# A change to a kernel

A Trainium2 kernel in raw Bass. Each change is traced through the code before it is run; then its result is given, and at the end why.

## The inputs

The reference program's inputs, by name, type and shape:

~~~text
x: float32 [8, 512, 512]
ctx_768: float32 [8, 77, 384]
L0_xattn_ln1_w: float32 [512]
L0_xattn_ln1_b: float32 [512]
L0_xattn_ln2_w: float32 [384]
L0_xattn_ln2_b: float32 [384]
L0_xattn_ln3_w: float32 [512]
L0_xattn_ln3_b: float32 [512]
L0_xattn_Wq: float32 [512, 512]
L0_xattn_Wkv: float32 [384, 1024]
L0_xattn_Wproj: float32 [512, 512]
L0_xattn_bproj: float32 [512]
L0_xattn_W1: float32 [512, 2048]
L0_xattn_b1: float32 [2048]
L0_xattn_W2: float32 [2048, 512]
L0_xattn_b2: float32 [512]
L1_xattn_ln1_g: float32 [512]
L1_xattn_ln1_b: float32 [512]
L1_xattn_ln2_g: float32 [512]
L1_xattn_ln2_b: float32 [512]
L1_xattn_ln3_g: float32 [512]
L1_xattn_ln3_b: float32 [512]
L1_xattn_sa_wq: float32 [512, 512]
L1_xattn_sa_bq: float32 [512]
L1_xattn_sa_wk: float32 [512, 512]
L1_xattn_sa_bk: float32 [512]
L1_xattn_sa_wv: float32 [512, 512]
L1_xattn_sa_bv: float32 [512]
L1_xattn_sa_wo: float32 [512, 512]
L1_xattn_sa_bo: float32 [512]
L1_xattn_ca_wq: float32 [512, 512]
L1_xattn_ca_bq: float32 [512]
L1_xattn_ca_wk: float32 [512, 384]
L1_xattn_ca_bk: float32 [512]
L1_xattn_ca_wv: float32 [512, 384]
L1_xattn_ca_bv: float32 [512]
L1_xattn_ca_wo: float32 [512, 512]
L1_xattn_ca_bo: float32 [512]
L1_xattn_mlp_w1: float32 [2048, 512]
L1_xattn_mlp_b1: float32 [2048]
L1_xattn_mlp_w2: float32 [512, 2048]
L1_xattn_mlp_b2: float32 [512]
~~~

## The kernel

This version passes the check below. Parts that the changes do not touch are left out, as marked.

~~~python
from contextlib import ExitStack
import numpy as np
import concourse.bass as bass
from concourse import mybir
F32 = mybir.dt.float32
F32R = mybir.dt.float32r
ACT = mybir.ActivationFunctionType
ALU = mybir.AluOpType
AX = mybir.AxisListType
P = 128
B, S, D = 8, 512, 512
L, CTX = 77, 384
H, HD = 16, 32
HID = 4 * D
KT = D // P
CT = CTX // P
TT = S // P
G = H // 4
# ... lines 19 to 31 left out
    def __init__(self, sem, per, unit=1):
        self.sem, self.per, self.unit = sem, per, unit
    def at(self, b, k):
        return (b * self.per + k + 1) * self.unit
    def no(self, i):
        return (i + 1) * self.unit
class Names:
    pass
class Phase:
# ... lines 41 to 43 left out
    def end(self):
# ... lines 45 to 50 left out
    def events(self, name, per=1, unit=1):
        self.sems.append(self.nc.alloc_semaphore(f"{self.name}_{name}"))
        return Count(self.sems[-1], per, unit)
def exists(b):
    return 0 <= b < B
def f32(ap):
    return ap.bitcast(F32)
# ... lines 58 to 63 left out
def add_hi(nc, hi, bank, bias):
    if bias is None:
        return nc.scalar.activation(hi, bank, ACT.Copy)
    return nc.scalar.activation(hi, bank, ACT.Identity, bias=bias)
def add_lo(nc, lo, hi, bank, bias):
    if bias is None:
        return nc.vector.tensor_tensor(lo, bank, f32(hi), ALU.subtract)
    return nc.vector.scalar_tensor_tensor(lo, bank, bias, f32(hi), ALU.add, ALU.subtract)
def diagonal(ap):
    return bass.AP(ap.tensor, ap.offset, [list(ap.ap[0]), [P + HD, 4], [1, HD]])
def weight_staging(ph, slots, parts=1):
# ... lines 75 to 90 left out
        at = 0
# ... lines 92 to 98 left out
def weight_hi(nc, wt, i):
    _, hi, _, scale = wt.chunks[i]
    return nc.scalar.activation(hi, wt.slots[i % wt.ns][:, 0:hi.shape[1]], ACT.Copy, scale=scale)
def weight_lo(nc, wt, i):
    _, hi, lo, scale = wt.chunks[i]
    return nc.vector.scalar_tensor_tensor(lo, wt.slots[i % wt.ns][:, 0:hi.shape[1]], scale, f32(hi),
                                          ALU.mult, ALU.subtract)
def token_buffers(ph, w, b, pars=1, temps=2, residual=None):
# ... lines 107 to 111 left out
    x.bias = ph.sb("bias", [P, D])
# ... lines 113 to 169 left out
def feed_forward(nc, name, cst, x_in, x_out, ln_w, ln_b, w1, b1, w2, b2_row, x_plus=None, plus_row=None):
    with ExitStack() as ctx:
        ph = Phase(nc, ctx, name)
# ... lines 173 to 196 left out
        def _(sp):
            def pro():
# ... lines 199 to 201 left out
                sp.dma_start(x.bias[:, :], b2_row.partition_broadcast(P)).then_inc(x.bias_in.sem, x.bias_in.unit)
# ... lines 203 to 239 left out
        def _(pe):
            def T(n, c):
# ... lines 242 to 292 left out
        def _(act):
            def gelu(b, j):
# ... lines 295 to 311 left out
                nc.scalar.activation(gh[:, j % 2, :], gf[:, j % 2, :], ACT.Copy).then_inc(e_gh.sem, e_gh.unit)
# ... lines 313 to 342 left out
        def _(dve):
            def lo(b, j):
                if e_gh.at(b, j) > 0:
                    dve.wait_ge(e_gh.sem, e_gh.at(b, j))
                nc.vector.tensor_tensor(gl[:, j % 2, :], gf[:, j % 2, :], f32(gh[:, j % 2, :]), ALU.subtract)\
# ... lines 348 to 352 left out
            def stat(n, t):
                if x.full[t].at(n, 0 if n == 0 else -1) > 0:
                    dve.wait_ge(x.full[t].sem, x.full[t].at(n, 0 if n == 0 else -1))
                ln_stats(nc, x, t).then_inc(x.e_st.sem, x.e_st.unit)
# ... lines 357 to 361 left out
            def normalise(n):
                if x.e_rs.at(n, 0) > 0:
                    dve.wait_ge(x.e_rs.sem, x.e_rs.at(n, 0))
                for t in range(TT):
                    ln_normalise(nc, x, t).then_inc(x.e_xn.sem, x.e_xn.unit)
# ... lines 367 to 370 left out
            def pro():
                cst.wait_cols(dve)
                for t in range(TT):
                    stat(0, t)
                aggregate(0)
                normalise(0)
# ... lines 377 to 381 left out
            def body(b, par, last):
                for j in range(1, JT):
# ... lines 384 to 386 left out
                    if not last:
                        if 1 <= j < 5:
                            stat(b + 1, j - 1)
                        if j == 5:
                            aggregate(b + 1)
                        if j == 6:
                            normalise(b + 1)
# ... lines 394 to 407 left out
        def _(pool):
# ... lines 409 to 424 left out
            def body(b, par, last):
# ... lines 426 to 434 left out
                if x_plus is not None:
                    if b == 0:
                        pool.wait_ge(plus_in.sem, plus_in.no(0))
                    for t in range(TT):
# ... lines 439 to 441 left out
                        nc.gpsimd.tensor_tensor(xp[:, t % 2, :], x.xs[:, t, :], plus[:, :], ALU.add)\
                            .then_inc(e_xp.sem, e_xp.unit)
# ... lines 444 to 460 stand in the diff
        W = {n: (ph.sb(f"{n}h", [P, KT, D], F32R), ph.sb(f"{n}l", [P, KT, D], F32R)) for n in ("wq", "wk", "wv", "wo")}
        KD, KM = 3 * HD, 3 * HD + 2
        stack = {n: ph.sb(f"stack_{n}", [P, 8, S], F32R) for n in "qk"}
        parts = {n: ph.sb(f"parts_{n}", [P, 2, S], F32R) for n in "qk"}
        V = ph.sb("V", [P, TT, 2, D], F32R)
# ... lines 466 to 474 left out
        onorm = ph.sb("onorm", [P, S])
        lnb = ph.sb("lnb", [P, KT, 2], F32R)
        bias_sum = ph.sb("bias_sum", [P, 3, KT])
        badj = ph.sb("badj", [P, 3, KT])
        oTh, oTl = ph.sb("oTh", [P, G, S], F32R), ph.sb("oTl", [P, G, S], F32R)
# ... lines 480 to 488 left out
        pj = ph.banks("pj", 2)
        s_bank = ctx.enter_context(nc.psum_tensor(f"{name}_s", [P, 2, S], F32))
        st_bank = ctx.enter_context(nc.psum_tensor(f"{name}_st", [P, 2, S], F32))
# ... lines 492 to 509 stand in the diff
        e_badj = ph.events("bias_set")
        xs_full = [ph.events(f"xs_full{t}", 1, 16) for t in range(TT)]
# ... lines 512 to 526 left out
        e_st, e_ex = ph.events("st"), ph.events("ex")
        e_eh = {e: ph.events(f"eh_{e}") for e in ("act", "pool")}
        e_el = {e: ph.events(f"el_{e}") for e in ("dve", "pool")}
# ... lines 530 to 536 stand in the diff
            by = table[n % 8]
            return n // 8 * table.count(by) + table[:n % 8].count(by)
        def steps_of(b):
            return range(b * STEPS - (LEAD_S if b == 0 else 0), (b + 1) * STEPS)
        def qk_no(b, g, kind):
            return 2 * (b * G + g) + "qk".index(kind)
        def done(kind, b, i):
            return e_unit.no(product_no[kind, b, i])
        block = ctx.enter_context(nc.Block())
        @block.sync
        def _(sp):
            def stacks(n, group, pair):
                pset = 2 * group + pair
                full = e_stack[pset % 4].sem
                sp.wait_ge(e_qkl.sem, e_qkl.no(2 * group + "qk".index(n)))
                if group >= 2:
                    sp.wait_ge(e_st.sem, e_st.no(8 * (group - 2) + 4 * pair + 3))
                for j in range(2 * pair, 2 * pair + 2):
                    src = f32(parts[n][HD * j:HD * (j + 1), :, :])
                    dst = f32(stack[n][:, 4 * (group % 2) + j, :])
                    once, twice = (src[:, 0, :], src) if n == "k" else \
                        (src[:, 1, :], src[:, 0:1, :].broadcast_to([HD, 2, S]))
                    sp.dma_start(dst[0:2 * HD, :], twice).then_inc(full, 16)
                    sp.dma_start(dst[2 * HD:3 * HD, :], once).then_inc(full, 16)
            def m_rows(h):
                sp.wait_ge(e_mc.sem, e_mc.no(h))
                sp.dma_start(f32(stack["q"][KD:KM, h % 8, :].rearrange("a (t n) -> a t n", t=TT)),
                             f32(mT[:, :])).then_inc(e_m[h % 2].sem, 16)
            def line_up(h):
                sp.wait_ge(e_ob.sem, e_ob.no(h))
                if h % 4 == 0 and h > 0:
                    sp.wait_ge(e_on.sem, e_on.no(h // 4 - 1))
                sp.dma_start(OLN[HD * (h % 4):HD * (h % 4 + 1), :, :],
                             osb[:, :]).then_inc(e_oln.sem, e_oln.unit)
            def store(b, t):
                sp.wait_ge(e_res.sem, e_res.at(b, t))
                sp.dma_start(x_new[b, t], rx[:, t % 2, :]).then_inc(stored[t % 2].sem, 16)
            def load_residual(b, t):
                if b * TT + t >= 2:
                    sp.wait_ge(stored[t % 2].sem, stored[t % 2].no((b * TT + t) // 2 - 1))
                sp.dma_start(rx[:, t % 2, :], x_res[b, t]).then_inc(rx_full[t % 2].sem, 16)
            def load(b, t):
                if b > 0:
                    sp.wait_ge(e_tr.sem, e_tr.at(b - 1, KT - 1))
                sp.dma_start(xs[:, t, :], x_old[b, t]).then_inc(xs_full[t].sem, 16)
            for t in range(TT):
                load(0, t)
            load_weights(sp, wt, 0, CHUNKS)
            for t in range(TT):
                load(1, t)
            for t in range(2):
                load_residual(0, t)
            for g in range(2):
                for n in "qk":
                    for pair in range(2):
                        stacks(n, g, pair)
            for b in range(B):
                for n in steps_of(b):
# ... lines 595 to 618 stand in the diff
            for t in range(TT):
                store(B - 1, t)
                if t < 2:
                    load_residual(B - 1, t + 2)
            for i in range(2):
                sp.wait_ge(stored[i].sem, stored[i].no(B * TT // 2 - 1))
# ... lines 625 to 631 stand in the diff
                    pe.wait_ge(e_vl.sem, e_vl.no(b * TT + i))
                elif kind == "O":
                    pe.wait_ge(e_res.sem, e_res.at(b, i))
# ... lines 635 to 644 stand in the diff
                    for t in range(TT):
                        last = nc.tensor.transpose(bank[:, t * P:(t + 1) * P], xs[:, t, i * P:(i + 1) * P],
# ... lines 647 to 649 left out
                if kind in "qk":
# ... lines 651 to 654 left out
                    last = product(nc, bank[:, :], wh[:, c, gs], wl[:, c, gs], hTh[:, c, :], hTl[:, c, :],
                                   c == 0, c == KT - 1)
                elif kind == "V":
                    ts = slice(i * P, (i + 1) * P)
                    wh, wl = W["wv"]
                    last = product(nc, bank[:, :], hTh[:, c, ts], hTl[:, c, ts], wh[:, c, :], wl[:, c, :],
                                   c == 0, c == KT - 1)
                else:
                    if i == 0 and c == 0:
                        pe.wait_ge(e_ol.sem, e_ol.no(b * G + G - 1))
                    ts = slice(i * P, (i + 1) * P)
                    wh, wl = W["wo"]
                    last = product(nc, bank[:, :], oTh[:, c, ts], oTl[:, c, ts], wh[:, c, :], wl[:, c, :],
# ... lines 668 to 681 left out
            def scores_T(n):
# ... lines 683 to 687 left out
                elif n > 0:
# ... lines 689 to 696 left out
            def m_transposed(h):
# ... lines 698 to 700 left out
                elif h == 1:
# ... lines 702 to 704 left out
            def PV(n, low):
# ... lines 706 to 709 left out
                else:
                    by = EH_BY[n % 8]
                    pe.wait_ge(e_eh[by].sem, e_eh[by].no(kth(EH_BY, n)))
                    if n % STEPS == 1:
# ... lines 714 to 728 left out
            def bias_products(n, first, i):
                for g in range(G):
                    for c in range(KT):
                        pe.wait_ge(wt.lo.sem, wt.lo.at(first + c // 2, 0))
                        for part in range(2):
                            last = nc.tensor.matmul(s_bank[:, 0, 2 * (i * G + g):2 * (i * G + g) + 2],
                                                    W[n][part][:, c, g * P:(g + 1) * P], lnb[:, c, :],
                                                    start=i != 1 and g == 0 and c == 0 and part == 0,
                                                    stop=i != 0 and g == G - 1 and c == KT - 1 and part == 1)
# ... lines 738 to 741 left out
            for kind, i in SA_FIRST:
# ... lines 743 to 745 left out
                if kind == "V" and i == 0:
                    pe.wait_ge(e_bsum.sem, e_bsum.no(0))
                    bias_products("wv", 4, 2)
                for c in range(1 if kind == "T" else KT):
# ... lines 750 to 753 left out
            for b in range(B):
                for n in steps_of(b):
                    if 0 <= n + LEAD_T < PAIRS:
                        scores_T(n + LEAD_T)
                    if n + LEAD_S < PAIRS:
                        scores(n + LEAD_S)
                    for half in range(2):
                        if n >= 0:
                            for kind, ahead, i, c in halves[2 * (n % STEPS) + half]:
                                if exists(b + ahead):
                                    piece(kind, b + ahead, i, c)
                            PV(n, half == 1)
                        if half == 0 and n % 2 == 0 and 0 <= n + 6 < PAIRS:
                            m_transposed((n + 6) // 2)
            for t in range(TT):
                for c in range(KT):
                    piece("O", B - 1, t, c)
        @block.scalar
        def _(act):
            def e_hi(n):
# ... lines 774 to 776 left out
                nc.scalar.activation(Eh[:, n % 2, :], E[:, n % 2, :], ACT.Copy).then_inc(e_eh["act"].sem, 1)
# ... lines 778 to 785 left out
            def o_out(h):
                act.wait_ge(e_pv.sem, e_pv.no(2 * h + 1))
                if h > 0:
                    act.wait_ge(e_oln.sem, e_oln.no(h - 1))
                nc.scalar.activation(osb[:, :], o_bank[h % 2][0:KD, :], ACT.Copy).then_inc(e_ob.sem, e_ob.unit)
            def m_copy(h):
                act.wait_ge(e_mt.sem, e_mt.no(h))
                if h >= 1:
                    act.wait_ge(e_m[(h - 1) % 2].sem, e_m[(h - 1) % 2].no((h - 1) // 2))
                nc.scalar.activation(mT[:, :], st_bank[0:2 * TT, 0, 0:P], ACT.Copy)\
                    .then_inc(e_mc.sem, e_mc.unit)
            def o_hi(g):
# ... lines 798 to 810 stand in the diff
                        .then_inc(e_hh.sem, e_hh.unit)
                    return
                act.wait_ge(e_unit.sem, done(kind, b, i))
                if kind == "V":
                    if b > 0 and i == 0:
                        act.wait_ge(e_vst.sem, e_vst.at(b - 1, H))
                    add_hi(nc, V[:, i, 0, :], bank[:, :], None).then_inc(e_v.sem, e_v.unit)
                elif kind in "qk":
                    if b * G + i > 0:
                        for pset in (2 * (b * G + i) - 2, 2 * (b * G + i) - 1):
                            act.wait_ge(e_stack[pset % 4].sem, e_stack[pset % 4].no(pset // 4))
                    add_hi(nc, parts[kind][:, 0, :], bank[:, :], badj[:, "qk".index(kind), i:i + 1])\
                        .then_inc(e_qkh.sem, e_qkh.unit)
            def weights_hi(first, end):
                for i in range(first, end):
# ... lines 826 to 829 left out
            for kind, i in SA_FIRST:
                if kind == "q" and i == 0:
                    act.wait_ge(e_badj.sem, e_badj.no(1))
                if kind == "V" and i == 0:
                    weights_hi(QK_CHUNKS, CHUNKS)
                evacuate(kind, 0, i)
# ... lines 836 to 850 stand in the diff
                                evacuate(kind, b_of, i)
                    if n % 2 == 0 and 0 <= n + 6 < PAIRS:
                        m_copy((n + 6) // 2)
            o_out(HEADS - 1)
            o_hi(GROUPS - 1)
        @block.vector
        def _(dve):
# ... lines 858 to 864 left out
            def e_lo(n):
# ... lines 866 to 869 left out
                nc.vector.tensor_tensor(El[:, n % 2, :], E[:, n % 2, :], f32(Eh[:, n % 2, :]), ALU.subtract)\
                    .then_inc(e_el["dve"].sem, 1)
            def o_inverse(g, half):
# ... lines 873 to 883 stand in the diff
                                                   ALU.mult, ALU.subtract).then_inc(e_hl.sem, e_hl.unit)
                elif kind == "V":
                    dve.wait_ge(e_v.sem, e_v.no(b * TT + i))
                    add_lo(nc, V[:, i, 1, :], V[:, i, 0, :], bank[:, :], None).then_inc(e_vl.sem, e_vl.unit)
                elif kind == "O":
                    dve.wait_ge(rx_full[i % 2].sem, rx_full[i % 2].no((b * TT + i) // 2))
                    dve.wait_ge(e_unit.sem, done(kind, b, i))
                    nc.vector.tensor_tensor(rx[:, i % 2, :], bank[:, :], rx[:, i % 2, :], ALU.add)\
                        .then_inc(e_res.sem, e_res.unit)
                else:
                    dve.wait_ge(e_qkh.sem, e_qkh.no(qk_no(b, i, kind)))
                    add_lo(nc, parts[kind][:, 1, :], parts[kind][:, 0, :], bank[:, :],
                           badj[:, "qk".index(kind), i:i + 1]).then_inc(e_qkl.sem, e_qkl.unit)
            def stat(n, t):
                dve.wait_ge(xs_full[t].sem, xs_full[t].no(n))
                nc.vector.bn_stats(stats[:, t, :], xs[:, t, :]).then_inc(e_stat.sem, e_stat.unit)
# ... lines 900 to 903 left out
            def normalise(n, t):
                dve.wait_ge(e_rs.sem, e_rs.no(n))
                nc.vector.tensor_scalar(xs[:, t, :], xs[:, t, :], mv[:, t, 0:1], rs[:, t:t + 1],
                                        ALU.subtract, ALU.mult).then_inc(e_xn.sem, e_xn.unit)
            def bias_sums(i, first, end):
                dve.wait_ge(e_bias.sem, e_bias.no(i))
                nc.vector.reduce_sum(bias_sum[:, first:end, :],
                                     s_bank[:, 0, 2 * G * first:2 * G * end].rearrange("p (i g a) -> p i g a", g=G, a=2),
                                     AX.X).then_inc(e_bsum.sem, e_bsum.unit)
                dve.wait_ge(e_bsum.sem, e_bsum.no(i))
                if i == 0:
                    nc.vector.scalar_tensor_tensor(badj[:, 0, :], bq, SCALE, bias_sum[:, 0, :], ALU.mult, ALU.add)\
                        .then_inc(e_badj.sem, e_badj.unit)
                    nc.vector.tensor_tensor(badj[:, 1, :], bkv[:, 0:KT], bias_sum[:, 1, :], ALU.add)\
                        .then_inc(e_badj.sem, e_badj.unit)
                else:
                    nc.vector.tensor_tensor(badj[:, 2, :], bkv[:, KT:2 * KT], bias_sum[:, 2, :], ALU.add)\
                        .then_inc(e_badj.sem, e_badj.unit)
            def weights_lo(first, end):
                for i in range(first, end):
# ... lines 924 to 928 left out
            nc.vector.tensor_tensor(lnb[:, :, 1], ln_b, f32(lnb[:, :, 0]), ALU.subtract).then_inc(e_lnb.sem, 1)
            for t in range(TT):
                stat(0, t)
            aggregate(0)
            for t in range(TT):
                normalise(0, t)
            weights_lo(0, QK_CHUNKS)
            for kind, i in SA_FIRST:
# ... lines 937 to 939 left out
                if kind == "V" and i == 0:
# ... lines 941 to 943 left out
            for t in range(TT):
                stat(1, t)
            aggregate(1)
            for t in range(TT):
                normalise(1, t)
            for b in range(B):
                for n in steps_of(b):
                    s = n % STEPS
                    if n % 8 == 2 and n >= 10:
# ... lines 953 to 961 stand in the diff
                        o_inverse((n - 9) // 8, 0)
                    if n >= 0:
# ... lines 964 to 978 stand in the diff
        def _(pool):
            def e_hi(n):
# ... lines 981 to 984 left out
            def e_lo(n):
# ... lines 986 to 989 left out
                nc.gpsimd.tensor_tensor(El[:, n % 2, :], E[:, n % 2, :], f32(Eh[:, n % 2, :]), ALU.subtract)\
                    .then_inc(e_el["pool"].sem, 1)
            def m_split(h):
                pool.wait_ge(e_mx.sem, e_mx.no(2 * h + 1))
                if h >= 2:
                    pool.wait_ge(e_mt.sem, e_mt.no(h - 2))
                nc.gpsimd.tensor_copy(mm[:, h % 2, 0:TT], nmax[:, h % 2, :]).then_inc(e_mm.sem, 1)
                pool.wait_ge(e_mm.sem, e_mm.at(h, 0))
                nc.gpsimd.tensor_tensor(mm[:, h % 2, TT:2 * TT], nmax[:, h % 2, :], f32(mm[:, h % 2, 0:TT]),
                                        ALU.subtract).then_inc(e_mm.sem, 1)
            def place_v(b, j, tiles=slice(0, TT)):
# ... lines 1001 to 1004 left out
                nc.gpsimd.tensor_copy(Vst[:, tiles, h % VS, :, 0:2].rearrange("p t d a -> p t a d"),
                                      f32(V[:, tiles, :, HD * j:HD * (j + 1)])).then_inc(e_vst.sem, e_vst.unit)
            def o_sum(g):
                pool.wait_ge(e_oln.sem, e_oln.no(4 * g + 3))
                nc.gpsimd.tensor_tensor(OLN[:, 0, :], OLN[:, 0, :], OLN[:, 1, :], ALU.add)\
                    .then_inc(e_sum.sem, e_sum.unit)
            def o_scaled(g):
                pool.wait_ge(e_sum.sem, e_sum.no(g))
                pool.wait_ge(e_ri.sem, e_ri.at(g, 1))
                if g >= 1:
# ... lines 1015 to 1027 stand in the diff
            nc.gpsimd.memset(f32(Vst[:, :, :, :, 2]), 1.0).then_inc(e_zero.sem, e_zero.unit)
            pool.wait_ge(e_zero.sem, e_zero.at(0, 0))
            nc.gpsimd.memset(f32(stack["k"][KD:KM, :, :]), 1.0).then_inc(e_zero.sem, e_zero.unit)
            pool.wait_ge(e_zero.sem, e_zero.at(0, 1))
            rsqrt(1)
# ... lines 1033 to 1049 stand in the diff
                    if s == 0:
                        place_v(b, 0, slice(2, TT))
# ... lines 1052 to 1061 stand in the diff
        N = B * L
        x = ph.sb("x", [L, B, CTX])
# ... lines 1064 to 1067 left out
        for (wh, wl), w in zip(W, (wk, wv)):
# ... lines 1069 to 1071 left out
        banks = ph.banks("bank", 8)
# ... lines 1073 to 1082 left out
        tiles = [(half, c) for half in range(2) for c in range(CT)]
        keys = [(g, half) for g in range(G) for half in range(2)]
# ... lines 1085 to 1087 left out
        def _(sp):
# ... lines 1089 to 1092 left out
        def _(dve):
# ... lines 1094 to 1096 left out
            if ln:
# ... lines 1098 to 1105 left out
                for b in range(B):
                    nc.vector.tensor_scalar(x[:, b, :], x[:, b, :], mv[:, b, 0:1], rs[:, b, :],
                                            ALU.subtract, ALU.mult)\
# ... lines 1109 to 1112 left out
            for u, (half, c) in enumerate(tiles):
                lo, hi = cTl[:, c, half * GL:(half + 1) * GL], cTh[:, c, half * GL:(half + 1) * GL]
                if ln:
# ... lines 1116 to 1119 left out
                    nc.vector.tensor_scalar(tmp[:, u % 2, :], banks[u][:, 0:GL], ln[0][:, c:c + 1],
                                            ln[1][:, c:c + 1], ALU.mult, ALU.add)\
# ... lines 1122 to 1124 left out
                    nc.vector.tensor_tensor(lo, tmp[:, u % 2, :], f32(hi), ALU.subtract).then_inc(e_hl.sem, e_hl.unit)
                else:
                    if e_hh.at(u, 0) > 0:
                        dve.wait_ge(e_hh.sem, e_hh.at(u, 0))
                    nc.vector.tensor_tensor(lo, banks[u][:, 0:GL], f32(hi), ALU.subtract).then_inc(e_hl.sem, e_hl.unit)
# ... lines 1130 to 1132 left out
            for u, (g, half) in enumerate(keys):
                if e_kh.at(u, 0) > 0:
                    dve.wait_ge(e_kh.sem, e_kh.at(u, 0))
                cols = slice(half * GL, (half + 1) * GL)
                add_lo(nc, Kl[:, g, cols], Kh[:, g, cols], banks[(NT + u) % 8][:, 0:GL],
# ... lines 1138 to 1144 left out
        def _(pool):
            if ln:
# ... lines 1147 to 1149 left out
                nc.gpsimd.tensor_scalar(ve[:, :, 0], mv[:, :, 1], EPS, 1.0, ALU.add, ALU.mult)\
# ... lines 1151 to 1158 left out
        def _(act):
# ... lines 1160 to 1163 left out
            for u, (half, c) in enumerate(tiles):
                hi = cTh[:, c, half * GL:(half + 1) * GL]
                if ln:
                    if e_hf.at(u, 0) > 0:
                        act.wait_ge(e_hf.sem, e_hf.at(u, 0))
                    nc.scalar.activation(hi, tmp[:, u % 2, :], ACT.Copy).then_inc(e_hh.sem, e_hh.unit)
                else:
                    if e_t.at(u, 0) > 0:
                        act.wait_ge(e_t.sem, e_t.at(u, 0))
                    nc.scalar.activation(hi, banks[u][:, 0:GL], ACT.Copy).then_inc(e_hh.sem, e_hh.unit)
# ... lines 1174 to 1176 left out
            for u, (g, half) in enumerate(keys):
                if e_k.at(u, 0) > 0:
                    act.wait_ge(e_k.sem, e_k.at(u, 0))
                add_hi(nc, Kh[:, g, half * GL:(half + 1) * GL], banks[(NT + u) % 8][:, 0:GL],
# ... lines 1181 to 1187 left out
            for b in range(B):
                if e_v.at(b, 0) > 0:
                    act.wait_ge(e_v.sem, e_v.at(b, 0))
                nc.scalar.activation(V[:, b, :], banks[(NT + NK + b) % 8][0:L, :], ACT.Copy)\
                    .then_inc(e_vc.sem, e_vc.unit)
        @block.tensor
        def _(pe):
# ... lines 1195 to 1223 left out
def cross_attention(nc, name, cst, x_in, x_out, ctx_in, ln_w, ln_b, ctx_ln, wq, bq, wk, bk, wv, bv, wo, bo_row):
    with ExitStack() as ctx:
        ph = Phase(nc, ctx, name)
# ... lines 1227 to 1241 left out
        oTh, oTl = ph.sb("oTh", [P, G, S], F32R), ph.sb("oTl", [P, G, S], F32R)
        x = token_buffers(ph, ln_w, ln_b, residual=stage[:, :, :].rearrange("p a (b d) -> p (a b) d", b=2))
        x_old, x_new = token_tiles(x_in), token_tiles(x_out)
        TILES = G * TT
        pj, s_bank, t_bank, o_bank = ph.banks("pj", 2), ph.banks("s", 2), ph.banks("t", 2), ph.banks("o", 2)
# ... lines 1247 to 1256 left out
        e_ri = ph.events("ri", TILES)
# ... lines 1258 to 1261 left out
        e_oh, e_ol = ph.events("oh", G), ph.events("ol", G)
        e_out = ph.events("out", TT)
        LEAD, LAG, S_BANKS = 6, 2, 2
# ... lines 1265 to 1274 left out
        def _(sp):
            def load(n, t):
                sp.dma_start(x.xs[:, t, :], x_old[n, t]).then_inc(x.full[t].sem, x.full[t].unit)
# ... lines 1278 to 1292 left out
            def store(b, tiles):
                for t in tiles:
                    if x.e_res.at(b, t) > 0:
                        sp.wait_ge(x.e_res.sem, x.e_res.at(b, t))
                    sp.dma_start(x_new[b, t], x.xr[:, t, :]).then_inc(x.stored[t].sem, x.stored[t].unit)
            def pro():
                for t in range(TT):
                    load(0, t)
                sp.dma_start(x.bias[:, :], bo_row.partition_broadcast(P)).then_inc(x.bias_in.sem, x.bias_in.unit)
# ... lines 1302 to 1331 left out
        def _(pe):
            def T(n, c, _=0):
# ... lines 1334 to 1344 left out
                ln_transpose(nc, x, pj[c % 2], c, cst.ident[:, :]).then_inc(x.e_tr.sem, x.e_tr.unit)
# ... lines 1346 to 1388 left out
            def PV(b, h):
                g, j = h // 4, h % 4
                if j == 0:
                    if e_ol.at(b, g - 2) > 0:
                        pe.wait_ge(e_ol.sem, e_ol.at(b, g - 2))
# ... lines 1394 to 1400 left out
            def O(b, t, c):
                if t == 0 and c == 0:
                    if e_ol.at(b, G - 1) > 0:
                        pe.wait_ge(e_ol.sem, e_ol.at(b, G - 1))
# ... lines 1405 to 1461 left out
        def _(act):
# ... lines 1463 to 1467 left out
            def exp(b, s):
# ... lines 1469 to 1473 left out
                for j in range(4):
                    keys = slice(j * L, (j + 1) * L)
                    last = nc.scalar.activation(Pr[:, g, qt, keys], s_bank[s % S_BANKS][:, keys], ACT.Exp,
                                                bias=nmax[:, g, qt, j:j + 1], accum_out=rsum[:, g, qt, j:j + 1])
                last.then_inc(e_ex.sem, e_ex.unit)
            def p_hi(b, h):
# ... lines 1480 to 1483 left out
                add_hi(nc, PTh[:, h % 2, :], t_bank[h % 2][0:L, :], None).then_inc(e_ph.sem, e_ph.unit)
            def o_hi(b, g):
                if e_pv.at(b, 4 * g + 3) > 0:
                    act.wait_ge(e_pv.sem, e_pv.at(b, 4 * g + 3))
                if e_out.at(b, -1) > 0:
                    act.wait_ge(e_out.sem, e_out.at(b, -1))
                add_hi(nc, oTh[:, g, :], o_bank[g % 2][:, :], None if bv is None else bv[:, g:g + 1])\
                    .then_inc(e_oh.sem, e_oh.unit)
            def whole(n, c):
# ... lines 1493 to 1496 left out
                ln_whole(nc, x, pj[c % 2], c).then_inc(x.e_hf.sem, x.e_hf.unit)
# ... lines 1498 to 1525 left out
        def _(dve):
# ... lines 1527 to 1538 left out
            def inverse(b, s):
                if e_ex.at(b, s) > 0:
                    dve.wait_ge(e_ex.sem, e_ex.at(b, s))
                nc.vector.reciprocal(rinv[:, s // TT, s % TT, :], rsum[:, s // TT, s % TT, :])\
                    .then_inc(e_ri.sem, e_ri.unit)
# ... lines 1544 to 1548 left out
            def o_lo(b, g):
                if e_oh.at(b, g) > 0:
                    dve.wait_ge(e_oh.sem, e_oh.at(b, g))
                add_lo(nc, oTl[:, g, :], oTh[:, g, :], o_bank[g % 2][:, :],
                       None if bv is None else bv[:, g:g + 1])\
                    .then_inc(e_ol.sem, e_ol.unit)
            def stat(n, t):
                if x.full[t].at(n, 0) > 0:
                    dve.wait_ge(x.full[t].sem, x.full[t].at(n, 0))
                ln_stats(nc, x, t).then_inc(x.e_st.sem, x.e_st.unit)
# ... lines 1559 to 1563 left out
            def normalise(n, t):
                if x.e_rs.at(n, 0) > 0:
                    dve.wait_ge(x.e_rs.sem, x.e_rs.at(n, 0))
                ln_normalise(nc, x, t).then_inc(x.e_xn.sem, x.e_xn.unit)
# ... lines 1568 to 1571 left out
            def add_output(b, t):
# ... lines 1573 to 1576 left out
                add_out(nc, x, pj[t % 2], t).then_inc(x.e_res.sem, x.e_res.unit)
            def pro():
                if bq is not None:
                    nc.vector.tensor_scalar(bqs[:, :], bq, SCALE, None, ALU.mult).then_inc(e_bqs.sem, e_bqs.unit)
# ... lines 1581 to 1632 left out
        def _(pool):
            def place_v(n, g, before):
                src = Vall[:, n, P * g:P * (g + 1)].rearrange("p (j d) -> p j d", j=4)
                if before:
                    if e_pn.at(*before) > 0:
                        pool.wait_ge(e_pn.sem, e_pn.at(*before))
# ... lines 1639 to 1648 left out
            def normal(b, s):
                if e_ri.at(b, s) > 0:
                    pool.wait_ge(e_ri.sem, e_ri.at(b, s))
# ... lines 1652 to 1666 left out
            def bias(b, t):
# ... lines 1668 to 1692 left out
            def body(b, par, last):
                for v in range(H):
                    before = None
                    if has_tile(last, v + LEAD - 1):
                        before = tile(b, v + LEAD - 1)
# ... lines 1698 to 1711 left out
class Constants:
    def __init__(self, nc, ctx, cols):
# ... lines 1714 to 1717 left out
        with nc.Block() as block:
            @block.gpsimd
            def _(pool):
# ... lines 1721 to 1725 left out
            def _(sp):
# ... lines 1727 to 1732 left out
        at, n = COL_AT[name]
# ... lines 1734 to 1775 left out
~~~

## The check

Each version is built for the chip and then run in the instruction-level simulator with its race detector on. The run must end, and the outputs must be finite and agree with the reference within bounds. A version can fail by a data race, a semaphore race, a deadlock, NaN or inf, wrong values, a read of memory that it has not written, or a refusal by the build. The simulator fills memory that was never written with NaN and refuses most reads of bytes that still belong to an earlier tile. The race detector takes semaphore waits and drains, with what follows from them, as order. Queue order serves between TensorE's matmuls and transposes, except in the row-tile case below; on another engine it does not order a compute instruction's write after an earlier compute instruction's read, whatever the distance. It also counts as data races, when nothing orders them, two engines on one PSUM bank and 32-partition quadrant, reads included; two matmuls from different row tiles of one tiling mode into one bank and quadrant; and two Pool instructions in which different Q7 cores both read or both write the same 16 partitions, the cores being counted from each operand's start partition. A wait on an engine's compute instruction covers its earlier compute instructions. Most reads of SBUF or PSUM bytes last written under another tensor's name are refused, padding included.

## Change 1, to the kernel above

~~~diff
--- before.py
+++ after.py
@@ -444,17 +444,18 @@
             pro()
             for b in range(B):
                 body(b, b % 2, b == B - 1)
-SA_ORDER = ([("q", 0, 2), ("k", 0, 2), ("O", -1, 0), ("O", -1, 1), ("q", 0, 3), ("k", 0, 3)]
-            + [("T", 1, c) for c in range(KT)] + [("O", -1, 2), ("O", -1, 3), ("q", 1, 0), ("k", 1, 0), ("V", 1, 0),
-                                                  ("V", 1, 1), ("q", 1, 1), ("k", 1, 1), ("V", 1, 2), ("V", 1, 3)])
+def quarters(kind, ahead, i, first=0, end=4):
+    return [(kind, ahead, i, c) for c in range(first, end)]
+SA_SLOTS = (quarters("q", 0, 2) + quarters("k", 0, 2) + [None] * 4 + quarters("O", -1, 0) + quarters("O", -1, 1)
+            + quarters("q", 0, 3) + quarters("k", 0, 3) + [("T", 1, 0, 0), None] + quarters("O", -1, 2, 0, 2)
+            + [("T", 1, 1, 0)] + quarters("O", -1, 2, 2, 4) + [("T", 1, 2, 0)] + quarters("O", -1, 3, 0, 2)
+            + [("T", 1, 3, 0)] + quarters("O", -1, 3, 2, 4) + quarters("q", 1, 0) + quarters("k", 1, 0)
+            + quarters("V", 1, 0) + quarters("V", 1, 1) + quarters("q", 1, 1) + quarters("k", 1, 1)
+            + quarters("V", 1, 2) + quarters("V", 1, 3))
 SA_FIRST = [("T", c) for c in range(KT)] + [("q", 0), ("k", 0)] + [("V", t) for t in range(TT)] + [("q", 1), ("k", 1)]
 STEPS = H * 2
-def sa_pieces():
-    quarters = [(*u, c) for u in SA_ORDER for c in range(1 if u[0] == "T" else KT)]
-    halves = [[] for _ in range(2 * STEPS)]
-    for i, q in enumerate(quarters):
-        halves[i * 2 * STEPS // len(quarters)].append(q)
-    return halves
+def sa_bank(kind, i):
+    return {"q": 0, "k": 1, "T": 0}.get(kind, i % 2 if kind == "V" or i < 2 else 1)
 def self_attention(nc, name, cst, x_in, x_biased, x_out, ln_w, ln_b, wq, bq, wk, bkv, wv, wo):
     with ExitStack() as ctx:
         ph = Phase(nc, ctx, name)
@@ -492,18 +493,32 @@
         o_bank = ph.banks("o", 2)
         PAIRS, HEADS, GROUPS = B * STEPS, B * H, B * G
         LEAD_S, LEAD_T = 8, 2
-        halves = sa_pieces()
-        ready = {u[:3]: half // 2 + half % 2 for half, quarters in enumerate(halves) for u in quarters}
+        halves = [[] for _ in range(2 * STEPS)]
+        ready = {}
+        for i, quarter in enumerate(SA_SLOTS):
+            if quarter:
+                half = i * 2 * STEPS // len(SA_SLOTS)
+                halves[half].append(quarter)
+                ready[quarter[:3]] = half // 2 + half % 2
         evacs = [[] for _ in range(PAIRS + 1)]
         units = [(kind, 0, i) for kind, i in SA_FIRST]
         for b in range(B):
-            for kind, ahead, i in SA_ORDER:
+            for kind, ahead, i in dict.fromkeys(q[:3] for q in SA_SLOTS if q):
                 if exists(b + ahead):
                     units.append((kind, b + ahead, i))
                     evacs[b * STEPS + ready[kind, ahead, i]].append(units[-1])
         units += [("O", B - 1, t) for t in range(TT)]
-        no = {u: i for i, u in enumerate(units)}
-        product_no = {u: i for i, u in enumerate(u for u in units if u[0] != "T")}
+        before = {}
+        for bank in range(2):
+            on_bank = [u for u in units if sa_bank(u[0], u[2]) == bank]
+            before.update(zip(on_bank[1:], on_bank))
+        finished = [(kind, 0, i) for kind, i in SA_FIRST if kind != "T"]
+        for b in range(B):
+            finished += [(k, b + a, i) for k, a, i, c in filter(None, SA_SLOTS) if c == KT - 1 and exists(b + a)]
+        finished += [("O", B - 1, t) for t in range(TT)]
+        stack_steps = sorted((max(ready[n, ahead, g] + 1, 8 * (g + 4 * ahead) + 4 * pair - 14), n == "k", pair, ahead, g)
+                             for n, ahead, g in ready if n in "qk" for pair in range(2))
+        product_no = {u: i for i, u in enumerate(finished)}
         e_lnb = ph.events("lnb_set", 2)
         e_bias = ph.events("bias_product")
         e_bsum = ph.events("bias_sum")
@@ -530,7 +545,7 @@
         e_pvh, e_pv = ph.events("pv_half"), ph.events("pv")
         e_ob, e_oln = ph.events("o_out"), ph.events("o_lined", 1, 16)
         e_sum, e_ri, e_on = ph.events("o_sum"), ph.events("o_inv", 2), ph.events("o_norm")
-        e_ob2, e_oh, e_ol = ph.events("o_biased"), ph.events("oh"), ph.events("ol")
+        e_oh, e_ol = ph.events("oh"), ph.events("ol")
         EH_BY = ("act", "act", "act", "act", "act", "pool", "act", "pool")
         EL_BY = ("pool", "dve", "pool", "dve", "pool", "dve", "pool", "dve")
         def kth(table, n):
@@ -595,24 +610,21 @@
                     s = n % STEPS
                     if n % 2 and 0 <= (n + 5) // 2 < HEADS:
                         m_rows((n + 5) // 2)
-                    if n % 2 == 0 and n >= 2:
+                    if n % 8 == 3 and n >= 3:
+                        line_up((n - 3) // 2)
+                    elif n % 2 == 0 and n % 8 != 2 and n >= 2:
                         line_up((n - 2) // 2)
                     if n < 0:
                         continue
-                    for step, kind, ahead, g, pair in ((3, "q", 0, 2, 0), (5, "k", 0, 2, 0), (6, "q", 0, 2, 1),
-                                                       (6, "k", 0, 2, 1), (10, "q", 0, 3, 0), (12, "k", 0, 3, 0),
-                                                       (14, "q", 0, 3, 1), (14, "k", 0, 3, 1), (19, "q", 1, 0, 0),
-                                                       (21, "k", 1, 0, 0), (22, "q", 1, 0, 1), (22, "k", 1, 0, 1),
-                                                       (27, "q", 1, 1, 0), (29, "k", 1, 1, 0), (30, "q", 1, 1, 1),
-                                                       (30, "k", 1, 1, 1)):
+                    for step, is_k, pair, ahead, g in stack_steps:
                         if step == s and exists(b + ahead):
-                            stacks(kind, (b + ahead) * G + g, pair)
-                    if s in (15, 16, 17, 18) and b + 2 < B:
-                        load(b + 2, s - 15)
-                    if b > 0 and s in (7, 9, 16, 18):
-                        store(b - 1, (7, 9, 16, 18).index(s))
-                    if b > 0 and s in (9, 11):
-                        load_residual(b - 1, 2 + (9, 11).index(s))
+                            stacks("qk"[is_k], (b + ahead) * G + g, pair)
+                    if s in (18, 19, 20, 21) and b + 2 < B:
+                        load(b + 2, s - 18)
+                    if b > 0 and s in (8, 9, 16, 19):
+                        store(b - 1, (8, 9, 16, 19).index(s))
+                    if b > 0 and s in (10, 11):
+                        load_residual(b - 1, s - 8)
                     if b > 0 and s in (20, 22):
                         load_residual(b, (20, 22).index(s))
             line_up(HEADS - 1)
@@ -625,7 +637,7 @@
         @block.tensor
         def _(pe):
             def bank_free(u):
-                kind, b, i = units[u - 2]
+                kind, b, i = before[u]
                 if kind == "T":
                     pe.wait_ge(e_hl.sem, e_hl.at(b, i))
                 elif kind == "V":
@@ -635,10 +647,9 @@
                 else:
                     pe.wait_ge(e_qkl.sem, e_qkl.no(qk_no(b, i, kind)))
             def piece(kind, b, i, c):
-                u = no[kind, b, i]
-                bank = pj[u % 2]
-                if c == 0 and u >= 2:
-                    bank_free(u)
+                bank = pj[sa_bank(kind, i)]
+                if c == 0 and (kind, b, i) in before:
+                    bank_free((kind, b, i))
                 if kind == "T":
                     if i == 0:
                         pe.wait_ge(e_xn.sem, e_xn.at(b, TT - 1))
@@ -798,13 +809,10 @@
                 act.wait_ge(e_on.sem, e_on.no(g))
                 if g % G == 0 and g >= G:
                     act.wait_ge(e_unit.sem, done("O", g // G - 1, TT - 1))
-                nc.scalar.activation(onorm[:, :], onorm[:, :], ACT.Identity, bias=badj[:, 2, g % G:g % G + 1])\
-                    .then_inc(e_ob2.sem, e_ob2.unit)
-                act.wait_ge(e_ob2.sem, e_ob2.no(g))
-                nc.scalar.activation(oTh[:, g % G, :], onorm[:, :], ACT.Copy).then_inc(e_oh.sem, e_oh.unit)
+                nc.scalar.activation(oTh[:, g % G, :], onorm[:, :], ACT.Identity, bias=badj[:, 2, g % G:g % G + 1])\
+                    .then_inc(e_oh.sem, e_oh.unit)
             def evacuate(kind, b, i):
-                u = no[kind, b, i]
-                bank = pj[u % 2]
+                bank = pj[sa_bank(kind, i)]
                 if kind == "T":
                     act.wait_ge(e_tr.sem, e_tr.at(b, i))
                     nc.scalar.activation(hTh[:, i, :], bank[:, :], ACT.Copy, scale=ln_w[:, i:i + 1])\
@@ -836,15 +844,17 @@
             act.wait_ge(e_badj.sem, e_badj.no(2))
             for b in range(B):
                 for n in steps_of(b):
-                    for g in range(GROUPS):
-                        if n == 8 * g + (17 if g % G == 0 else 11):
-                            o_hi(g)
-                    if n % 2 == 0 and n >= 2:
+                    if n % 2 == 0 and n % 8 != 4 and n >= 2:
                         o_out((n - 2) // 2)
                     if 0 <= n + 1 < PAIRS and EH_BY[(n + 1) % 8] == "act":
                         e_hi(n + 1)
                     if 0 <= n + LEAD_T < PAIRS:
                         exp(n + LEAD_T)
+                    if n % 8 == 4 and n >= 4:
+                        o_out((n - 2) // 2)
+                    for g in range(GROUPS):
+                        if n == 8 * g + (18 if g % G == 0 else 12):
+                            o_hi(g)
                     if n >= 0:
                         for kind, b_of, i in evacs[n]:
                             if kind != "O":
@@ -873,11 +883,8 @@
                 dve.wait_ge(e_oln.sem, e_oln.no(4 * g + 3))
                 cols = slice(half * S // 2, (half + 1) * S // 2)
                 nc.vector.reciprocal(OLN[:, 2, cols], OLN[:, 2, cols]).then_inc(e_ri.sem, e_ri.unit)
-            def o_lo(g):
-                dve.wait_ge(e_oh.sem, e_oh.no(g))
-                add_lo(nc, oTl[:, g % G, :], oTh[:, g % G, :], onorm[:, :], None).then_inc(e_ol.sem, e_ol.unit)
             def finish(kind, b, i):
-                bank = pj[no[kind, b, i] % 2]
+                bank = pj[sa_bank(kind, i)]
                 if kind == "T":
                     dve.wait_ge(e_hh.sem, e_hh.at(b, i))
                     nc.vector.scalar_tensor_tensor(hTl[:, i, :], bank[:, :], ln_w[:, i:i + 1], f32(hTh[:, i, :]),
@@ -953,9 +960,6 @@
                         o_inverse((n - 10) // 8, 1)
                     if n + LEAD_S < PAIRS:
                         maximum(n + LEAD_S)
-                    for g in range(GROUPS):
-                        if n == 8 * g + (17 if g % G == 0 else 11):
-                            o_lo(g)
                     if 0 <= n + 1 < PAIRS and EL_BY[(n + 1) % 8] == "dve":
                         e_lo(n + 1)
                     if n % 8 == 1 and n >= 9:
@@ -964,15 +968,14 @@
                         for u in evacs[n]:
                             finish(*u)
                     if n >= 0 and b + 2 < B:
-                        if s in (19, 20, 21, 22):
-                            stat(b + 2, s - 19)
-                        if s == 23:
+                        if s in (21, 22, 23, 24):
+                            stat(b + 2, s - 21)
+                        if s == 24:
                             aggregate(b + 2)
-                        if s in (25, 27, 29, 31):
-                            normalise(b + 2, (s - 25) // 2)
+                        if s in (26, 28, 30, 31):
+                            normalise(b + 2, (26, 28, 30, 31).index(s))
             o_inverse(GROUPS - 1, 0)
             o_inverse(GROUPS - 1, 1)
-            o_lo(GROUPS - 1)
             for t in range(TT):
                 finish("O", B - 1, t)
         @block.gpsimd
@@ -1015,13 +1018,18 @@
                     pool.wait_ge(e_ol.sem, e_ol.no(g - 1))
                 nc.gpsimd.tensor_tensor(onorm[:, :], OLN[:, 0, :], OLN[:, 2, :], ALU.mult)\
                     .then_inc(e_on.sem, e_on.unit)
+            def o_lo(g):
+                pool.wait_ge(e_oh.sem, e_oh.no(g))
+                nc.gpsimd.scalar_tensor_tensor(oTl[:, g % G, :], onorm[:, :], badj[:, 2, g % G:g % G + 1],
+                                               f32(oTh[:, g % G, :]), ALU.add, ALU.subtract)\
+                    .then_inc(e_ol.sem, e_ol.unit)
             def rsqrt(n):
                 pool.wait_ge(e_mv.sem, e_mv.at(n, TT - 1))
                 nc.gpsimd.tensor_scalar(ve[:, :], mv[:, :, 1], EPS, 1.0, ALU.add, ALU.mult)\
                     .then_inc(e_ve.sem, e_ve.unit)
                 pool.wait_ge(e_ve.sem, e_ve.no(n))
                 nc.gpsimd.tensor_tensor(rs[:, :], ve[:, :], power[:, :], ALU.pow).then_inc(e_rs.sem, e_rs.unit)
-            PLACE = {1: 0, 2: 1, 3: 2, 4: 3, 5: 4, 6: 5, 7: 6}
+            PLACE = {1: 0, 2: 2, 3: 2, 4: 4, 5: 4, 6: 6, 7: 6}
             nc.gpsimd.memset(power[:, :], -0.5).then_inc(e_power.sem, e_power.unit)
             pool.wait_ge(e_power.sem, e_power.no(0))
             rsqrt(0)
@@ -1033,17 +1041,19 @@
             for b in range(B):
                 for n in steps_of(b):
                     s = n % STEPS
+                    for g in range(GROUPS):
+                        if n == 8 * g + (19 if g % G == 0 else 13):
+                            o_lo(g)
+                    if n % 2 == 0 and 0 <= n + 6 < PAIRS:
+                        m_split((n + 6) // 2)
                     if n % 8 == 2 and n >= 10:
+                        o_sum((n - 10) // 8)
                         o_scaled((n - 10) // 8)
                     if 0 <= n + 1 < PAIRS and EH_BY[(n + 1) % 8] == "pool":
                         e_hi(n + 1)
-                    if n % 8 == 1 and n >= 9:
-                        o_sum((n - 9) // 8)
                     if 0 <= n + 1 < PAIRS and EL_BY[(n + 1) % 8] == "pool":
                         e_lo(n + 1)
-                    if n % 2 and 0 <= n + 7 < PAIRS:
-                        m_split((n + 7) // 2)
-                    if s == STEPS - 3 and (n < 0 or b + 1 < B):
+                    if s == STEPS - 4 and (n < 0 or b + 1 < B):
                         place_v(b + (n >= 0), 0, slice(0, 2))
                     if n < 0:
                         continue
@@ -1052,10 +1062,11 @@
                     for j in range(1, H):
                         if s == PLACE.get(j, 2 * j - 8):
                             place_v(b, j)
-                    if s == 23 and b + 2 < B:
+                    if s == 25 and b + 2 < B:
                         rsqrt(b + 2)
             o_sum(GROUPS - 1)
             o_scaled(GROUPS - 1)
+            o_lo(GROUPS - 1)
 def context_kv(nc, name, cst, ctx_in, ln, wk, bk, wv, Kh, Kl, V, later):
     with ExitStack() as ctx:
         ph = Phase(nc, ctx, name)
~~~

### Trace

1. The hunks in order.
 - `SA_SLOTS` replaces `SA_ORDER`: 73 entries, two idle spans, and T pieces interleaved with O quarters. `sa_bank` fixes the `pj` bank.
 - `halves`, `ready`, `before`, `finished`, `stack_steps` and `product_no` are rebuilt.
 - `e_ob2` is removed.
 - SP: new steps for `line_up`, `stacks`, `load`, `store` and `load_residual`.
 - PE: `bank_free` uses `before[u]`.
 - ACT: `o_hi` writes `oTh` from `onorm` with the bias. `o_out` and `o_hi` move (18/12).
 - DVE: `o_lo` is removed, and statistics and normalise move.
 - Pool: gains `o_lo` (19/13). `o_sum`, `m_split`, `place_v` and `rsqrt` move, and a final `o_lo` is added.

2. Slot arithmetic, half = i*64//73.
 - q2 is i 0..3, halves 0,0,1,2, ready 1. k2 ends at half 6, ready 3.
 - O0 is i 12..15, ending at half 13, ready 7. O1 ends at 16, ready 8.
 - q3 ends at 20, ready 10. k3 ends at 23, ready 12. T0 is half 24, ready 12.
 - O2 is halves 26, 27, 28, 29, ready 15. T1 is half 28, ready 14. T2 is half 30, ready 15.
 - O3 is 31, 32, 34, 35, ready 18. T3 is half 33, ready 17.
 - q(1,0) runs 35..38, ready 19. k(1,0) is ready 21.
 - V0, V1 are ready 23, 25. q1, k1 are 26, 28. V2, V3 are 30, 32.
 - The last index, 72, gives half 63, so no list index overflows. `evacs` has PAIRS + 1 entries, and exists() drops the ahead units of the last batch.

3. Banks. Can two open groups share one?
 - Bank 0 order: q2, O0, q3, T0..T3, q, V0, q1, V2. Bank 1 order: k2, O1, k3, O2, O3, k, V1, k1, V3.
 - T1 at half 28 splits O2, but T1 is on bank 0 and O2 on bank 1. T3 splits O3 in the same way. No group is interrupted on its own bank.

4. Does `bank_free` make PE wait on something later in another queue?
 - O3 starts at half 31 (step 15) and needs finish(O2), which DVE does in `evacs[15]` = [O2, T2]. O2 ended at half 29, and T2 at half 30 is issued before O3.
 - T3 at half 33 needs T2, finished by DVE in step 15. q(1,0) at half 35 needs T3, finished in step 17, and its product is at half 33. k(1,0) at half 39 needs O3, finished in step 18.
 - In the first batch no O exists, and `before` simply links the remaining units. No cycle.

5. `product_no`. Matmul products complete in the order of their c == KT-1 quarters: q2, k2, O0, O1, q3, k3, O2, O3, q, k and so on. `finished` lists exactly that, so the `e_unit` thresholds agree.

6. SP stacks.
 - `stack_steps` gives q2 at 2 and 6, k2 at 4 and 6, q3 at 11 and 14, k3 at 13 and 14, q(1,0) at 20 and 22, k(1,0) at 22 and 22, q(1,1) at 27 and 30, k(1,1) at 29 and 30.
 - Every step exceeds its `ready`. Heads 8 and 9 are scored from step 8, after steps 2 and 4. For group 4 pair 0, `e_st.no(19)` is met by scores_T(19), issued at step 17. This closes.

7. Residual and input transfers.
 - Stores at 8, 9, 16, 19 follow finishes at 7, 8, 15, 18. Residual loads at 10 and 11 follow the stores at 8 and 9. Loads at 20 and 22 wait for `stored[...]` from 16 and 19.
 - Loads of xs at 18..21 follow T3 at step 16. Statistics run at 21..24, aggregate at 24, rsqrt at 25, normalise from 26. The order is producible.

8. Output rows.
 - `line_up` runs h=0 at n=3, 1 at 4, 2 at 6, 3 at 8, 4 at 11, 5 at 12; 126 falls at n=254 and 127 after the loop. None is missing or doubled.
 - `line_up(4)` waits for `e_on.no(0)`, from `o_scaled(0)` in Pool at n=10. That needs `e_oln` of head 3 (SP n=8) and `e_ri.at(0, 1)` (DVE n=10). Both arrive, so group 0 passes.
 - `o_out` on ACT keeps ascending heads: 0 at n=2, 1 at 4 after exp, 2 at 6, 3 at 8, 4 at 10.

9. Pool's earlier pieces.
 - `m_split(h)` moves from n=2h-7 to n=2h-6, and needs `e_mx` of pair 2h+1 = n+7, issued by DVE at n-1. PE's `m_transposed` of the same h is issued in step n. It closes.
 - `place_v` heads 2 and 3 at s=2, heads 4 and 5 at s=4, heads 6 and 7 at s=6 precede the PV of pairs 4, 8 and 12. The slot wait inside it is left out.

10. The new Pool `o_lo`.
 - Operands `onorm`, `badj`, `oTh` and `oTl` are all SBUF, so the PSUM ban does not apply. `onorm` and `badj` are written before use, and `e_oh` orders ACT's `oTh` write. The Trainium skill does not say whether this Pool form is refused.
 - Arithmetic: `onorm + badj - hi` matches the former low part.

11. Does the Pool queue place `o_lo` before whatever waits for it?
 - The call is `if n == 8 * g + (19 if g % G == 0 else 13): o_lo(g)`, with G = 16 // 4 = 4. So g=0 is at n=19, g=1 at 21, g=2 at 29, g=3 at 37, g=4 at 51.
 - `o_scaled((n - 10) // 8)` runs at n % 8 == 2: g=0 at 10, g=1 at 18, g=2 at 26, g=5 at 50.
 - Inside it, `if g >= 1:` leads to `pool.wait_ge(e_ol.sem, e_ol.no(g - 1))`. For g=1 that is e_ol >= 1.
 - The only increment of self-attention's `e_ol` is now `.then_inc(e_ol.sem, e_ol.unit)` in Pool's `o_lo`. The DVE version, which ran `o_lo(0)` at n=17, and its tail call are deleted.
 - The first such increment is `o_lo(0)` at Pool n=19, behind the wait at n=18 in the same instruction stream.

12. Could the loop at the top of the step rescue it?
 - It tests equality with 19 only, so at n=18 it issues nothing for g=0. For g=1..3 it does lead the next scaling (21 before 26, 29 before 34, 37 before 42). Only groups with g % 4 == 0 fail: 19 after 18, 51 after 50.
 - A sequencer does not pass its own unsatisfied wait to reach a later instruction, so Pool stops inside step 18 of batch 0.

13. What follows.
 - ACT's `o_hi(0)` at n=18 may fill `oTh`, yet `e_ol` stays 0. `e_on` stays at 1, so SP's `line_up(8)` at n=19 waits for `e_on.no(1)` for ever. Pool's halves of Eh and El also stop, so PE's PV stops. No queue can supply e_ol = 1.

14. Anything met earlier?
 - Up to n=18 the bank handovers, stacks and `place_v` moves showed no unordered pair. ACT's read of `onorm` in `o_hi(0)` follows its `e_on` wait, and Pool's overwrite of it is exactly what is blocked.
 - The self-wait is certain on every schedule. A refusal of the Pool instruction form is only a remote possibility. The forecast is a deadlock at Pool's `o_scaled(1)`.

Verdict before the run: it deadlocks (chance of passing: 3 in 100).

### Result

The version was refused by the build.

~~~text
ValueError: I-24528: Engine Pool is invalid for TensorScalarPtr instruction. Must be DVE. A scalar_tensor_tensor runs only on the Vector engine (DVE), and the compiler refuses the program. Use nc.vector.scalar_tensor_tensor
  line 1757, in program: self_attention(nc, "L1sa", cst, x[2], x_biased, x[3], c("L1_ln1_g"), c("L1_ln1_b"), a["L1_sa_wq"],
  line 981, in self_attention: @block.gpsimd
  line 1046, in _: o_lo(g)
  line 1023, in o_lo: nc.gpsimd.scalar_tensor_tensor(oTl[:, g % G, :], onorm[:, :], badj[:, 2, g % G:g % G + 1],
~~~

## Trying a fix

The build refuses `nc.gpsimd.scalar_tensor_tensor` at line 1023, reached from `o_lo(g)` at line 1046: that form runs only on DVE. The change set this off by moving `o_lo` from DVE to Pool; no other printed Pool call uses the form. Step 11 names a second fault behind it: Pool reaches `o_scaled(1)` at n=18, waiting for e_ol >= 1, before its own `o_lo(0)` at n=19; groups 4, 8 and so on repeat it. A repair needs a DVE low part that includes the bias, queued after ACT's `o_hi` can run and no later than Pool's next scaling. DVE steps 8g+18 and 8g+12, matching `o_hi`, supply both. Merely changing the engine name inside Pool's block would leave the instruction in the wrong stream.

~~~diff
--- before.py
+++ after.py
@@ -884,4 +884,8 @@
                 cols = slice(half * S // 2, (half + 1) * S // 2)
                 nc.vector.reciprocal(OLN[:, 2, cols], OLN[:, 2, cols]).then_inc(e_ri.sem, e_ri.unit)
+            def o_lo(g):
+                dve.wait_ge(e_oh.sem, e_oh.no(g))
+                add_lo(nc, oTl[:, g % G, :], oTh[:, g % G, :], onorm[:, :],
+                       badj[:, 2, g % G:g % G + 1]).then_inc(e_ol.sem, e_ol.unit)
             def finish(kind, b, i):
                 bank = pj[sa_bank(kind, i)]
@@ -961,4 +965,7 @@
                     if n + LEAD_S < PAIRS:
                         maximum(n + LEAD_S)
+                    for g in range(GROUPS):
+                        if n == 8 * g + (18 if g % G == 0 else 12):
+                            o_lo(g)
                     if 0 <= n + 1 < PAIRS and EL_BY[(n + 1) % 8] == "dve":
                         e_lo(n + 1)
@@ -977,4 +984,5 @@
             o_inverse(GROUPS - 1, 0)
             o_inverse(GROUPS - 1, 1)
+            o_lo(GROUPS - 1)
             for t in range(TT):
                 finish("O", B - 1, t)
@@ -1019,9 +1027,4 @@
                 nc.gpsimd.tensor_tensor(onorm[:, :], OLN[:, 0, :], OLN[:, 2, :], ALU.mult)\
                     .then_inc(e_on.sem, e_on.unit)
-            def o_lo(g):
-                pool.wait_ge(e_oh.sem, e_oh.no(g))
-                nc.gpsimd.scalar_tensor_tensor(oTl[:, g % G, :], onorm[:, :], badj[:, 2, g % G:g % G + 1],
-                                               f32(oTh[:, g % G, :]), ALU.add, ALU.subtract)\
-                    .then_inc(e_ol.sem, e_ol.unit)
             def rsqrt(n):
                 pool.wait_ge(e_mv.sem, e_mv.at(n, TT - 1))
@@ -1042,7 +1045,4 @@
                 for n in steps_of(b):
                     s = n % STEPS
-                    for g in range(GROUPS):
-                        if n == 8 * g + (19 if g % G == 0 else 13):
-                            o_lo(g)
                     if n % 2 == 0 and 0 <= n + 6 < PAIRS:
                         m_split((n + 6) // 2)
@@ -1067,5 +1067,4 @@
             o_sum(GROUPS - 1)
             o_scaled(GROUPS - 1)
-            o_lo(GROUPS - 1)
 def context_kv(nc, name, cst, ctx_in, ln, wk, bk, wv, Kh, Kl, V, later):
     with ExitStack() as ctx:
~~~

`add_lo` on DVE is an accepted form, already used with a bias. At n=18 DVE waits for ACT's `o_hi(0)`, whose printed inputs come from earlier work or from PE's start of step 18, so Pool's `o_scaled(1)` gets e_ol = 1. Group 3 is ready at n=36, before PE's first O quarter at n=37; group 31 is in the tail. The remaining risk is a wait in a left-out line or a fault elsewhere in the rescheduling that the refusal hid. Chance of passing: 77 in 100.

The patched version passed the check.

The pass confirms that both low-part placement and engine are acceptable to the check: the refusal is gone and nothing hangs; the patched version was not run on a chip. The patch cures the fault. It gives up one part of the change, the move of `o_lo` to Pool, and keeps the unbiased `onorm` and the slots. The deadlock of step 11 was never run alone. No other printed Pool call needs mending. The text before the patch says that a repair needs a DVE low part that includes the bias. That is too strong: the kernel before the change put the bias into `onorm` first and used a plain subtract, so the biased form is one choice.

## Why change 1 failed

The rule that decides the case comes from the build's message: a `scalar_tensor_tensor` runs only on the Vector engine. Pool's body is traced while the program is built, so the first `o_lo(g)` call there raises the error before any semaphore value or schedule matters.

Before the change two things protected these lines. `o_lo` stood in DVE's block, and ACT had already put the bias into `onorm`, so `add_lo` with None was a plain two-input subtract. The change folded the bias into `o_hi`, which left `onorm` unbiased and made the low part a three-operand form, and moved it to Pool at the same time.

On a chip. The build refuses this version, so no program exists and nothing reaches a chip.

The trace in hindsight. Step 10 met the faulty line and let it go. It checked that the operands were SBUF and that the arithmetic matched, then left open whether the form is refused. Step 14 called a refusal "only a remote possibility" with nothing to support that. In the printed kernel every `scalar_tensor_tensor` is on `nc.vector`, while the printed Pool compute calls are `tensor_tensor`, `tensor_scalar`, `tensor_copy` and `memset`. That was a reason to doubt the new form, though not proof of the rule.

The deadlock of steps 11 to 13 holds on the printed lines but was not run. The patched version does not have it: `o_lo(0)` is in DVE's queue at n=18 and `o_lo(4)` at n=50, so Pool's wait in `o_scaled(1)` or `o_scaled(5)` no longer stands in front of its own increment.

To carry over. When a change moves an instruction to another engine, check that the engine accepts that instruction form before tracing semaphores; `scalar_tensor_tensor` is refused on Pool.
